# A change to a kernel

A Trainium2 kernel in raw Bass. Each change is traced through the code before it is run; then its result is given, and at the end why.

## The inputs

From the reference program:

~~~python
kernel_name = 'mk_decoder_postln_d2_seqx_r4_792e1f'
~~~

The reference program's inputs, by name, type and shape:

~~~text
x: float32 [8, 256, 256]
ctx_768: float32 [8, 256, 192]
L0_attn_W_qkv: float32 [256, 768]
L0_attn_b_qkv: float32 [768]
L0_attn_W_vconv: float32 [256, 3]
L0_xattn_Wv: float32 [128, 256]
L0_xattn_bv: float32 [128]
L0_xattn_Wt: float32 [128, 192]
L0_xattn_bt: float32 [128]
L0_ffn_w1_w: float32 [1024, 256]
L0_ffn_w1_s: float32 [1024]
L0_ffn_w2_w: float32 [1024, 256]
L0_ffn_w2_s: float32 [1024]
L0_ffn_h1_w: float32 [1024, 1024]
L0_ffn_h1_s: float32 [1024]
L0_ffn_h2_w: float32 [1024, 1024]
L0_ffn_h2_s: float32 [1024]
L0_ffn_w3_w: float32 [256, 1024]
L0_ffn_w3_s: float32 [256]
L1_attn_Wqkv: float32 [768, 256]
L1_attn_bqkv: float32 [768]
L1_attn_Wout: float32 [256, 256]
L1_attn_bout: float32 [256]
L1_attn_proj: float32 [16, 16, 64]
L1_xattn_Wq: float32 [256, 256]
L1_xattn_bq: float32 [256]
L1_xattn_Wk: float32 [192, 256]
L1_xattn_bk: float32 [256]
L1_xattn_Wv: float32 [192, 256]
L1_xattn_bv: float32 [256]
L1_xattn_Wo: float32 [256, 256]
L1_xattn_bo: float32 [256]
L1_ffn_gate_w: float32 [256, 8]
L1_ffn_w1: float32 [8, 256, 1024]
L1_ffn_b1: float32 [8, 1024]
L1_ffn_w2: float32 [8, 1024, 256]
L1_ffn_b2: float32 [8, 256]
~~~

## The kernel

This version passes the check below. Parts that the changes do not touch are left out, as marked.

~~~python
from contextlib import ExitStack
import numpy as np
import concourse.bass as bass
from concourse import mybir
F32 = mybir.dt.float32
F32R = mybir.dt.float32r
U32 = mybir.dt.uint32
ALU = mybir.AluOpType
ACT = mybir.ActivationFunctionType
AX = mybir.AxisListType
P = 128
B, S, D = 8, 256, 256
DC = 192
TT = S // P
NT = B * TT
KC = D // P
CK = DC // 2
HID = 1024
FC = HID // P
NH, DH, M = 16, 16, 64
NE = 8
SB = 512
NSB = B * S // SB
BPS = SB // S
EPS_LN = 1e-5
DELTA = 1e-6
CLAMP = 10000.0
MASKED = -2.0 ** 126
CW = 1024
TOPK = 2
BT = 256
XPB = B * S // BT
NBK = (TOPK * B * S - NE) // BT + NE
NONE = 1 << 20
PAIRS = NH // 2
QUADS = NH // 4
NPIECE = 2 * KC + 2 * FC + 2
BR = BT // P
PAIR = 2
NQ = FC // PAIR
AHEAD = 2
W1C, W2C = KC * HID + FC, FC * D + D
def f(ap):
    return ap.bitcast(F32)
class Line:
    def __init__(self, e, own):
        self.e, self.own, self.n, self.met = e, own, 0, {}
    def wait_ge(self, sem, value):
        if value > self.met.get(id(sem), 0):
            self.e.wait_ge(sem, value)
            self.met[id(sem)] = value
    def mark(self, made):
        made.then_inc(self.own, 1)
        self.n += 1
    def wait_own(self):
        self.wait_ge(self.own, self.n)
class Use:
    def __init__(self, bank, filled, full, drained, turn):
        self.ap, self.filled, self.full, self.drained, self.turn = bank, filled, full, drained, turn
        self.done = turn + 1
def in_rounds(items):
    order = []
    for n, (first, prio, name, args, at) in enumerate(items):
        for step, r in enumerate(range(at) if isinstance(at, int) else at):
            order.append((first + r, prio if isinstance(prio, int) else prio[step], first, n, name, step, args))
    return [x[4:] for x in sorted(order)]
def ab_steps():
    items = [(0, 0, "X", (0,), 1), (5, 0, "RC", (), 1), (0, 0, "WQ", (), 1)]
    items += [(max(0, b - 2), 0, "X", (b,), 1) for b in range(1, B)]
    items += [(4, 0, "P0", (), 1)]
    items += [(1 + b, 1, "A", (b,), 6) for b in range(B)]
    items += [(2, 0, "WB", (), 1)]
    items += [(6 + b, 0, "B", (b,), 7) for b in range(B)]
    return in_rounds(items)
def de_steps():
    items = [(0, 5, "CN", (b,), 1) for b in range(B - BPS, B)]
    for b in range(B):
        d = 4 + PAIRS * b
        e = d + 18
        items.append((d - 4, 5, "XT", (b,), 1))
        items.append((d - 2, 5, "DPRE", (b,), (0, 0, 2)))
        items += [(d - 1 + 2 * i, (3, 2, 4, 3), "QUAD", (b, i), (0, 1, 1, 3)) for i in range(QUADS)]
        items += [(d + 5 + 4 * c, 5, "DDR", (b, c), 1) for c in range(KC)]
        items.append((d + 10, 5, "DFIN", (b,), 4))
        items.append((e - 6, 5, "EPRE", (b,), (0, 1, 2, 7)))
        items += [(e + p, (0, 1, 2), "PAIR", (b, p), (0, 2, 4)) for p in range(PAIRS)]
        items += [(e + 8 + 4 * c, 5, "EDR", (b, c), 1) for c in range(KC)]
        items.append((e + 13, 5, "EFIN", (b,), (0, 1, 2, 4, 4, 5, 7, 8)))
    return in_rounds(items)
def f_steps():
    return in_rounds([(NQ * j + q, 0, "BLK", (j, q), 4 if q == NQ - 1 else 3) for j in range(NBK) for q in range(NQ)])
def g_steps():
    return in_rounds([(b, 0, "SUM", (b,), 3) for b in range(B)])
AB, DE, FS, GS = ab_steps(), de_steps(), f_steps(), g_steps()
def bank_order():
    every, low, held, upper, wide = range(8), range(6), range(6, 8), range(4, 8), range(8, 10)
    out = []
    takes = {("A", 0): "vqk", ("A", 1): "scu", ("A", 2): "p", ("A", 3): "o", ("A", 5): "x",
             ("B", 1): "v", ("B", 2): "n", ("B", 4): "rd", ("B", 6): "x"}
    for name, step, args in AB:
        out += [((name, k, *args), every) for k in takes.get((name, step), "")]
    for s in range(NSB):
        for n in range(4):
            out += [(("C", "g", s, 2 * n + oo, mat), every) for oo in range(2) for mat in range(2)]
        out += [(("C", "h", s, layer, o), every) for layer in range(2) for o in range(FC)]
        out += [(("C", "y", b), every) for b in range(s * BPS, (s + 1) * BPS)]
    for name, step, args in DE:
        if name == "XT":
            out.append((("C", "x", *args), upper))
        elif name == "DPRE":
            out.append((("D", "qkv"[step], *args), upper))
        elif name == "QUAD" and step == 0:
            out.append((("D", "f", *args), wide))
        elif name == "QUAD" and step < 3:
            out.append((("D", "s", *args, step - 1), wide))
        elif name == "QUAD":
            out.append((("D", "a", *args), upper))
        elif name in ("DDR", "EDR"):
            out.append(((name[0], "t", *args), upper))
        elif name == "EPRE" and step:
            out.append((("E", "kqv"[step - 1], *args), upper))
        elif name == "PAIR" and step == 0:
            out.append((("E", "s", *args), wide))
        elif name == "PAIR" and step == 1:
            out += [(("E", "p", *args, i), upper) for i in range(2)]
        elif name == "PAIR" and args[1] % 2:
            out.append((("E", "a", args[0], args[1] // 2), upper))
        elif name in ("DFIN", "EFIN"):
            key = {0: "c", 1: "o", 3: "x", 5: "l", 7: "r"}.get(step)
            out += [((name[0], key, *args), upper)] if key else []
    out += [(("F", "n"), low), (("F", "i"), low), (("F", "x", 0), low)]
    for name, step, (j, q) in FS:
# ... lines 133 to 139 left out
def build(nc, a, out):
    ctx, mid, early, late = ExitStack(), ExitStack(), ExitStack(), ExitStack()
    first_pieces, dw_scope, part, fpart, cpart = (ExitStack() for _ in range(5))
    with ctx:
        def sem(name):
            return ctx.enter_context(nc.semaphore(name))
        def sb(name, shape, dt=F32, scope=ctx, side="left"):
            return scope.enter_context(nc.sbuf_tensor(name, shape, dt, side=side))
        def hilo(name, shape, scope, side="left"):
            return [sb(f"{name}_{n}", shape, F32R, scope, side) for n in ("hi", "lo")]
        def ring(n, make):
            return [make(i) for i in range(n)]
        psum = ctx.enter_context(nc.psum_tensor("bank", [P, 8 * 512], F32))
# ... lines 153 to 155 left out
        for key, group in bank_order():
            stage = "D" if key[:2] == ("C", "x") else key[0]
            if stage in "DF" and stage not in turns_before:
                turns_before[stage] = list(turns)
# ... lines 160 to 170 left out
        iota8 = sb("iota8", [P, NE])
        shares = sb("shares", [P, NT, TOPK])
        before = sb("before", [P, P], F32R)
        ones_r = sb("ones_r", [P, P], F32R)
        seen = sb("seen", [P, NE], F32R)
        codes = sb("codes", [P, NT, TOPK], U32)
        block_no = sb("block_no", [P, NBK])
        row_no = sb("row_no", [P, 1])
        none_t = sb("none", [P, (NE * B * S + BT) // P], U32)
        ln = {k: [(sb(f"ln{k}_stats{i}", [P, TT, 6]), sb(f"ln{k}_mv{i}", [P, TT, 2]), sb(f"ln{k}_rstd{i}", [P, TT]))
                  for i in range(2)] for k in "ABCDE"}
        s_var, s_pow, s_scale, s_x, s_xhi = ({k: sem(f"ln{k}_{n}") for k in "ABCDE" if n != "xhi" or k != "E"}
                                             for n in ("var", "pow", "scale", "x", "xhi"))
        xt_hi = sb("xt_hi", [P, KC, B * S], F32R, mid)
        xt_lo = sb("xt_lo", [P, KC, B * S], F32R, mid)
        resid = ring(3, lambda i: sb(f"resid{i}", [P, TT, D], F32, mid))
        ctx_raw = ring(2, lambda i: sb(f"ctx_raw{i}", [CK, 2, S], F32, mid))
        ctx_t = ring(2, lambda i: hilo(f"ctx{i}", [CK, 2, S], mid))
        stage_room = sb("staging", [P, 2 * KC * 3 * D], F32, mid)
        staging = [stage_room[:, i * KC * 3 * D:(i + 1) * KC * 3 * D] for i in range(2)]
        x_rows = nc.dram_tensor("x_rows", (B * S, D), F32, kind="Internal").ap()
        y_rows = nc.dram_tensor("y_rows", (TOPK * B * S, D), F32, kind="Internal").ap()
        split_qk = ring(2, lambda i: nc.dram_tensor(f"split_qk{i}", (2, 2, 4, 4 * DH, KC * S), F32, kind="Internal").ap())
        slot_codes = nc.dram_tensor("slot_codes", (NE * B * S + BT, 1), U32, kind="Internal").ap()
        def xt(b):
            return [(xt_hi[:, k, b * S:(b + 1) * S], xt_lo[:, k, b * S:(b + 1) * S]) for k in range(KC)]
        def staged(i, source):
            n = int(np.prod(source.shape[1:]))
            return staging[i][0:source.shape[0], 0:n].rearrange("p (a b) -> p a b", a=source.shape[1])
        xraw = ring(2, lambda i: sb(f"xraw{i}", [P, KC, S], F32, early))
        wqkv = hilo("wqkv", [P, KC, 3 * D], early)
        mask_a = sb("mask_a", [P, P], F32, early)
        bqkv = sb("bqkv", [P, 6], F32, early)
        wconv = sb("wconv", [P, KC, 3], F32, early)
        wraw = ring(3, lambda i: sb(f"wraw{i}", [P, CW], F32, first_pieces, "right"))
        wpiece = [hilo("wpiece0", [P, CW], first_pieces, "right")]
        qa = ring(2, lambda i: sb(f"qa{i}", [P, KC, S], F32, early))
        ka = ring(2, lambda i: sb(f"ka{i}", [P, KC, S], F32, early))
        vpad = ring(2, lambda i: sb(f"vpad{i}", [P, KC, S + 2], F32, early))
        uT = ring(2, lambda i: sb(f"uT{i}", [P, KC, S], F32, early))
        cT = ring(2, lambda i: sb(f"cT{i}", [P, KC, S], F32, early))
        utok = ring(2, lambda i: sb(f"utok{i}", [P, TT, D], F32, early))
        ctok = ring(2, lambda i: sb(f"ctok{i}", [P, TT, D], F32, early))
        prob_a = ring(2, lambda i: sb(f"probA{i}", [P, 3 * P], F32, early))
        probt_a = ring(2, lambda i: sb(f"probTA{i}", [P, 3 * P], F32, early))
        small_a = ring(3, lambda i: sb(f"smallA{i}", [P, 16], F32, early))
        ndiag_a = ring(2, lambda i: sb(f"ndiagA{i}", [P, TT, P], F32, early))
        wv_b, wt_b = hilo("bwv", [P, KC, P], early), hilo("bwt", [CK, 2, P], early)
        b_bias = sb("b_bias", [P, 2], F32, early)
        vt = ring(4, lambda i: sb(f"vt{i}", [P, 2, S], F32, early))
        sq = ring(2, lambda i: sb(f"sq{i}", [P, 2, S], F32, early))
        rn = ring(4, lambda i: sb(f"rn{i}", [P, 4], F32, early))
        dgt = ring(2, lambda i: sb(f"dgt{i}", [P, TT, P], F32, early))
        rec = ring(2, lambda i: sb(f"recB{i}", [P, TT, S], F32, early))
        early.close()
        l_ident, l_ab, l_mask, l_wqkv = sem("l_ident"), sem("l_ab"), sem("l_mask"), ring(3, lambda i: sem(f"l_wqkv{i}"))
        l_xt, l_x, l_stage = ring(2, lambda i: sem(f"l_xt{i}")), ring(2, lambda i: sem(f"l_x{i}")), ring(2, lambda i: sem(f"l_stage{i}"))
        l_ctx, l_piece = ring(2, lambda i: sem(f"l_ctx{i}")), ring(3, lambda i: sem(f"l_piece{i}"))
        l_rt, w_empty = sem("l_rt"), sem("w_empty")
        s_xdve, s_xpool, s_wqkv, s_bw, s_before = sem("xdve"), sem("xpool"), sem("wqkv"), sem("bw"), sem("before")
        s_const, s_rtmem, s_none, s_vz = sem("const"), sem("rtmem"), sem("none"), sem("vz")
        s_u, s_conv, s_nm, s_phi = sem("a_u"), sem("a_conv"), sem("a_nm"), sem("a_phi")
        s_ctx, s_rn, s_dg = sem("ctx"), sem("b_rn"), sem("b_dg")
        s_piece = sem("piece")
        scale_a = float(D) ** -0.5
        def third(w, k):
            n = "qkv".index(k) * D
            return w[:, :, n:n + D]
        dw = hilo("dw", [P, KC, 3 * D], dw_scope)
        wpiece += [hilo(f"wpiece{n}", [P, CW], late, "right") for n in (1, 2)]
        hid = ring(2, lambda i: hilo(f"hid{i}", [P, FC, SB], late, "right"))
        hf = ring(2, lambda i: sb(f"hf{i}", [P, SB], F32, late, "right"))
        sg = ring(2, lambda i: sb(f"sg{i}", [P, SB], F32, late, "right"))
        scl = sb("ffn_scales", [P, 4, FC], F32, late, "right")
        s3b = sb("ffn_s3", [P, D], F32, late, "right")
        late.close()
        first_pieces.close()
        l_ffn, s_hid, s_dw = sem("l_ffn"), sem("hid"), sem("dw")
        sbp = lambda name, shape, dt=F32: sb(name, shape, dt, part, "right")
        xd = [sbp(f"xd_{n}", [P, KC, S], F32R) for n in ("hi", "lo")]
        xe = [sbp(f"xe_{n}", [P, KC, S], F32R) for n in ("hi", "lo")]
        v_d = sbp("v_d", [P, TT, NH, 32])
        v_e = ring(2, lambda i: sbp(f"v_e{i}", [P, TT, NH, 32]))
        acc = {k: sbp(f"acc_{k}", [P, 2, S]) for k in "DE"}
        rin2 = {k: sbp(f"rin_{k}", [P, NH]) for k in "DE"}
        ctok2 = {k: sbp(f"ctxtok_{k}", [P, TT, D]) for k in "DE"}
        cT2 = {k: [sbp(f"ctxT_{k}_{n}", [P, KC, S], F32R) for n in ("hi", "lo")] for k in "DE"}
        eq, ek = hilo("eq", [P, KC, D], part, "right"), hilo("ek", [CK, 2, D], part, "right")
        ev, eo = hilo("ev", [CK, 2, D], part, "right"), hilo("eo", [P, KC, D], part, "right")
        ebq, ebk = sbp("ebq", [P, KC]), sbp("ebk", [P, KC])
        ebv, ebo = sbp("ebv", [P, D]), sbp("ebo", [P, D])
        dwo = [sbp(f"dwo_{n}", [P, KC, D], F32R) for n in ("hi", "lo")]
        proj = sbp("proj", [P, PAIRS, P])
        dbias, dbv, dbo = sbp("dbias", [P, 2 * KC]), sbp("dbv", [P, D]), sbp("dbo", [P, D])
        mask_d = sbp("mask_d", [P, 3 * P])
        qk_d = sbp("qkD", [P, KC, 2, S])
        feat = ring(2, lambda i: sbp(f"feat{i}", [P, 2, 2, S]))
        aw = ring(4, lambda i: sbp(f"aw{i}", [P, 2, 3 * P]))
        qk_raw, qk_hi, qk_lo = sbp("qk_raw", [P, KC, S]), sbp("qk_hi", [P, KC, S], F32R), sbp("qk_lo", [P, KC, S], F32R)
        q_e, k_e = ([x[:, i, :].rearrange("p (j s) -> p j s", j=PAIRS) for i in range(2)] for x in (xt_hi, xt_lo))
        top_e = ring(2, lambda i: sbp(f"topE{i}", [P, 2 * TT]))
        low_e = sbp("lowE", [P, 2 * TT])
        shift_e = ring(3, lambda i: sbp(f"shiftE{i}", [P, 2 * TT, S]))
        prob_e = [stage_room[:, i * 4 * S:(i + 1) * 4 * S].rearrange("p (i k s) -> p i k s", i=2, k=TT) for i in range(3)]
        xtf = sbp("xtf", [P, KC, S])
        rt = ring(2, lambda i: sbp(f"route{i}", [P, TT, 13, NE]))
        ridx = ring(2, lambda i: sbp(f"ridx{i}", [P, TT, NE], U32))
        slot = ring(2, lambda i: sbp(f"slot{i}", [P, TT, TOPK], U32))
        both = ring(2, lambda i: sbp(f"both{i}", [P, TT, NE], F32R))
# ... lines 280 to 318 left out
        def product(pe, o, pairs, start=True, stop=True):
            n = len(pairs)
            for i, ((sh, sl), (mh, ml)) in enumerate(pairs):
                pe.e.matmul(o, sl, mh, start=start and i == 0, stop=False)
                pe.e.matmul(o, sh, ml, start=False, stop=False)
                made = pe.e.matmul(o, sh, mh, start=False, stop=stop and i == n - 1)
            return made
        def transposes(pe, parts):
            for dst, src in parts:
                n = src.shape[0]
                made = pe.e.transpose(dst, src, ident[0:n, 0:n])
            return made
        def quarters(ap, tile):
            return [(ap[:, c * S + t * P:c * S + (t + 1) * P], tile[:, t, c * P:(c + 1) * P]) for c in range(KC) for t in range(TT)]
        def ln_stats(dve, fam, b, r):
            stats, mv, rstd = ln[fam][b % 2]
            dve.wait_own()
            for t in range(TT):
                made = dve.e.bn_stats(stats[:, t, :], r[:, t, :])
            dve.mark(made)
            dve.wait_own()
            dve.wait_ge(s_x[fam], b - 1)
            for t in range(TT):
                made = dve.e.bn_aggr(mv[:, t, :], stats[:, t, :])
            dve.mark(made)
            dve.wait_own()
            dve.e.tensor_scalar(rstd[:, :], mv[:, :, 1], EPS_LN, None, ALU.add).then_inc(s_var[fam], 1)
        def ln_pow(pool, fam, b):
            _, _, rstd = ln[fam][b % 2]
            pool.wait_ge(s_const, 1)
            pool.wait_ge(s_var[fam], b + 1)
            pool.e.tensor_tensor(rstd[:, :], rstd[:, :], minus_half[:, 0:TT], ALU.pow).then_inc(s_pow[fam], 1)
        def ln_scale(dve, fam, b):
            _, mv, rstd = ln[fam][b % 2]
            dve.wait_ge(s_pow[fam], b + 1)
            dve.e.scalar_tensor_tensor(out=mv[:, :, 0], in0=mv[:, :, 0], scalar=-1.0, in1=rstd[:, :], op0=ALU.mult,
                                       op1=ALU.mult).then_inc(s_scale[fam], 1)
        def ln_apply(act, fam, k, r):
            _, mv, rstd = ln[fam][k % 2]
            b = k % B
            act.wait_ge(s_scale[fam], k + 1)
            for t in range(TT):
                made = act.e.activation(x_tok[:, b * TT + t, :], r[:, t, :], ACT.Identity, scale=rstd[:, t:t + 1],
                                        bias=mv[:, t, 0:1])
            made.then_inc(s_x[fam], 1)
        def ln_pe(pe, fam, b):
            u = use[fam, "x", b]
            pe.wait_ge(l_ident, 32)
            pe.wait_ge(s_x[fam], b + 1)
            pe.wait_ge(u.drained, u.turn)
            transposes(pe, quarters(u.ap, x_tok[:, b * TT:(b + 1) * TT, :])).then_inc(u.filled, 1)
        def ln_hi(act, fam, b, hi):
            u = use[fam, "x", b]
            act.wait_ge(u.filled, u.full)
            act.e.activation(hi, u.ap[:, :].rearrange("p (c t) -> p c t", c=KC), ACT.Identity).then_inc(s_xhi[fam], 1)
        def ln_lo(dve, fam, b, hi, lo):
            u = use[fam, "x", b]
            dve.wait_ge(s_xhi[fam], b + 1)
            dve.e.tensor_tensor(lo, u.ap[:, :].rearrange("p (c t) -> p c t", c=KC), f(hi), ALU.subtract).then_inc(u.drained, 1)
        def xt_part(x, b):
            return x[:, :, b * S:(b + 1) * S]
        def wait_x(line, b):
            line.wait_ge(*((s_xdve, b + 1) if b < 2 else (s_xpool, b - 1)))
        def wait_xt(line, stage, b):
            u = use[stage, "x", b]
            line.wait_ge(u.drained, u.done)
        def stored(line, n):
            for which in range(2):
                line.wait_ge(w_qk[which], 16 * 8 * ((n + 1 - which) // 2))
        def piece_done(m):
            s, n = divmod(m, NPIECE)
            if n < 4:
                return use["C", "g", s, 2 * n + 1, 1]
            return use["C", "h", s, (n - 4) // FC, (n - 4) % FC] if n < NPIECE - 2 else use["C", "y", s * BPS + BPS - 1]
        def one_hot(line, b):
            r = rt[b % 2]
            oh, idf = r[:, :, 3:5, :], r[:, :, 6, :]
            line.wait_ge(l_rt, 16 * 5)
            line.wait_ge(s_rf, b + 1)
            for t in range(TT):
                for j in range(TOPK):
                    made = line.e.tensor_scalar(oh[:, t, j, :], iota8[:, :], idf[:, t, j:j + 1], None, ALU.is_equal)
            line.mark(made)
            line.wait_own()
            line.e.tensor_tensor(both[b % 2][:, :, :], oh[:, :, 0, :], oh[:, :, 1, :], ALU.add).then_inc(s_rb, 1)
        def set_shares(line, b):
            r = rt[b % 2]
            line.wait_ge(s_rs, b + 1)
            for t in range(TT):
                made = line.e.tensor_scalar(shares[:, b * TT + t, :], r[:, t, 2, 0:TOPK], r[:, t, 5, 3:4], 1.0, ALU.mult, ALU.mult)
            made.then_inc(s_sh, 1)
        def add_seen(line, b):
            u = use["E", "r", b]
            line.wait_ge(u.filled, u.full)
            line.wait_ge(s_seen, b)
            line.wait_ge(s_rb, b + 1)
            line.mark(line.e.tensor_tensor(seen[:, :], f(seen[:, :]), f(both[b % 2][:, 0, :]), ALU.add))
            line.wait_own()
            line.e.tensor_tensor(seen[:, :], f(seen[:, :]), f(both[b % 2][:, 1, :]), ALU.add).then_inc(s_seen, 1)
        def w1_cols(j, q):
            return w1raw[j % 4][:, 0:KC * HID].rearrange("p (k n) -> p k n", k=KC)[:, :, q * PAIR * P:(q + 1) * PAIR * P]
        def w2_cols(j, q):
            return w2raw[j % 4][:, q * PAIR * D:(q + 1) * PAIR * D].rearrange("p (k n) -> p k n", k=PAIR)
        def pool_program(pool):
            def split(pair, raw, done):
                pool.mark(pool.e.tensor_scalar(pair[0], raw, 1.0, 0.0, ALU.mult, ALU.add))
                pool.wait_own()
                pool.e.tensor_tensor(pair[1], raw, f(pair[0]), ALU.subtract).then_inc(done, 1)
            def piece(m):
                pool.wait_ge(l_piece[m % 3], 16 * (m // 3 + 1))
                if m >= 3:
                    old = piece_done(m - 3)
                    pool.wait_ge(old.filled, old.full)
                split([w[:, :] for w in wpiece[m % 3]], wraw[m % 3][:, :], s_piece)
            def context(n):
                pool.wait_ge(l_ctx[n % 2], 16 * (n // 2 + 1))
                if n >= 2:
                    old = use["B", "v", n - 2] if n < B + 2 else use["E", "v", n - 2 - B]
                    pool.wait_ge(old.filled, old.full)
                split([c[:, :, :] for c in ctx_t[n % 2]], ctx_raw[n % 2][:, :, :], s_ctx)
# ... lines 439 to 442 left out
            for name, step, args in AB:
# ... lines 444 to 471 left out
                elif name == "B":
# ... lines 473 to 475 left out
                    elif step == 2:
                        u = use["B", "n", b]
                        pool.wait_ge(u.drained, u.done)
                        pool.e.tensor_tensor(rn[b % 4][:, :], rn[b % 4][:, :], minus_half[:, :], ALU.pow).then_inc(s_rn, 1)
                    elif step == 4:
                        ln_pow(pool, "B", b)
# ... lines 482 to 491 left out
            def add_bias(stage, b, bo, l_bo, n_bo):
                before_it = "C" if stage == "D" else "D"
                old = use[before_it, "x", b]
                pool.wait_ge(l_bo, n_bo)
                pool.wait_ge(s_x[before_it], b + 1)
                pool.wait_ge(old.filled, old.full)
                for t in range(TT):
                    x = x_tok[:, b * TT + t, :]
                    made = pool.e.tensor_tensor(x, x, bo[:, :], ALU.add)
                made.then_inc(s_xb[stage], 1)
# ... lines 502 to 552 left out
            def gather(dst, rows, index, done):
                pool.e.indirect_dma_start(dst, None, rows, bass.IndirectOffsetOnAxis(ap=index, axis=0)).then_inc(done, 16)
            def gather_weights(j):
                pool.wait_ge(s_fw, 1)
                if j >= 4:
                    old = use["F", "h", j - 4, NQ - 1]
                    pool.wait_ge(old.drained, old.done)
                gather(w1raw[j % 4][:, :], a["F_w1"], wrow_i[:, j:j + 1], l_w1[j % 4])
                if j >= 4:
                    old = use["F", "y", j - 4]
                    pool.wait_ge(old.drained, old.done)
                gather(w2raw[j % 4][:, :], a["F_w2"], wrow_i[:, j:j + 1], l_w2[j % 4])
            def gather_x(j):
                pool.wait_ge(s_tok, 1)
                for i in range(2):
                    pool.wait_ge(w_rows[i], 16 * B // 2)
                if j >= 4:
                    old = use["F", "x", j - 4]
                    pool.wait_ge(old.filled, old.full)
                for t in range(BR):
                    gather(xg[j % 4][:, t, :], x_rows, token_i[:, t * NBK + j:t * NBK + j + 1], l_xg[j % 4])
            def split_w(n):
                pool.wait_ge(s_w2hi, n + 1)
                pool.e.tensor_tensor(w2[n % 6][1][:, 1, :], w2_cols(*divmod(n, NQ))[:, 1, :], f(w2[n % 6][0][:, 1, :]),
                                     ALU.subtract).then_inc(s_w2lp, 1)
# ... lines 578 to 607 left out
        def sync_program(sp):
            def load(dst, src, done):
                sp.e.dma_start(dst, src).then_inc(done, 16)
            def piece(m):
                if m >= 3:
                    sp.wait_ge(s_piece, m - 2)
                load(wraw[m % 3][:, :], a["C_w"][m % NPIECE], l_piece[m % 3])
            for name, step, args in AB:
                if name == "X":
                    b, = args
                    if b >= 2:
                        sp.wait_ge(*((s_xdve, b - 1) if b < 4 else (s_xpool, b - 3)))
                    load(xraw[b % 2][:, :, :], a["xT"][:, :, b * S:(b + 1) * S], l_xt[b % 2])
                    if b == 0:
# ... lines 622 to 680 left out
            def stack_heads(b, which):
                n, held = 2 * b + which, split_qk[b % 2][which]
                sp.wait_ge(l_qk[b % 2], 16 * 2 * (b // 2))
                for part, (src, done) in enumerate(((qk_hi, s_qkhi), (qk_lo, s_qklo))):
                    sp.wait_ge(done, n + 1)
                    for r in range(4):
                        if (r // 2 if which else r % 2) == part:
                            for i in range(2):
                                load(held[i, r], f(src[i * 4 * DH:(i + 1) * 4 * DH, :, :]).rearrange("p c s -> p (c s)"), w_qk[which])
                sp.wait_ge(w_qk[which], 16 * 8 * (b + 1))
                if b >= 2:
                    old = use["E", "s", b - 2, PAIRS - 1]
                    sp.wait_ge(old.filled, old.full)
                load(f((q_e if which else k_e)[b % 2]).rearrange("p j s -> p (j s)"),
                     held.rearrange("i r (d j) s -> (i r d) (j s)", j=4), l_qk[b % 2])
            for name, step, args in DE:
# ... lines 697 to 702 left out
                elif name == "EFIN" and step == 4:
                    sp.wait_ge(s_x["E"], b + 1)
                    load(x_rows[b * S:(b + 1) * S, :].rearrange("(t p) d -> p t d", p=P), x_tok[:, b * TT:(b + 1) * TT, :], w_rows[b % 2])
            for i in range(3):
# ... lines 707 to 710 left out
            for name, step, (b,) in GS:
                if step == 2:
                    sp.wait_ge(s_x["C"], B + b + 1)
                    load(out[b * TT:(b + 1) * TT].rearrange("t p d -> p t d"), x_tok[:, b * TT:(b + 1) * TT, :], w_out)
            sp.wait_ge(w_out, 16 * B)
# ... lines 716 to 719 left out
        def tensor_program(pe):
# ... lines 721 to 859 left out
            def drain_heads(stage, b, c):
                u, last = use[stage, "t", b, c], use[stage, "a", b, 2 * c + 1]
                pe.wait_ge(last.drained, last.done)
                pe.wait_ge(u.drained, u.turn)
                into = u.ap[:, :].rearrange("p (t q h) -> p t q h", t=TT, q=2)
                transposes(pe, [(into[:, t, q], acc[stage][:, q, t * P:(t + 1) * P]) for t in range(TT) for q in range(2)]).then_inc(u.filled, 1)
# ... lines 866 to 886 left out
            for name, step, args in DE:
                if name == "XT":
                    ln_pe(pe, "C", *args)
                elif name == "DPRE":
# ... lines 891 to 895 left out
                    if step < 2:
                        for c in range(KC):
                            col = (step * KC + c) * P
                            made = product(pe, u.ap[:, c * S:(c + 1) * S],
                                           [((dw[0][:, i, col:col + P], dw[1][:, i, col:col + P]), (xd[0][:, i, :], xd[1][:, i, :]))
                                            for i in range(KC)])
                    else:
                        for t in range(TT):
                            rows = slice(t * P, (t + 1) * P)
# ... lines 905 to 951 left out
                elif name == "EPRE" and step:
# ... lines 953 to 957 left out
                    if key == "q":
                        wait_xt(pe, "D", b)
                    else:
                        pe.wait_ge(s_ctx, B + b + 1)
                    pe.wait_ge(u.drained, u.turn)
                    for j in range(2):
# ... lines 964 to 968 left out
                        elif key == "k":
                            made = product(pe, u.ap[:, j * S:(j + 1) * S],
                                           [((ek[0][:, i, cols], ek[1][:, i, cols]), (cxh[:, i, :], cxl[:, i, :]))
                                            for i in range(2)])
                        else:
                            made = product(pe, u.ap[:, j * D:(j + 1) * D],
                                           [((cxh[:, i, cols], cxl[:, i, cols]), (ev[0][:, i, :], ev[1][:, i, :]))
# ... lines 976 to 1051 left out
            def block_x(j):
                u = use["F", "x", j]
                pe.wait_ge(l_xg[j % 4], 16 * BR * (j // 4 + 1))
                pe.wait_ge(u.drained, u.turn)
                transposes(pe, [(u.ap[:, c * BT + t * P:c * BT + (t + 1) * P], xg[j % 4][:, t, c * P:(c + 1) * P])
                                for c in range(KC) for t in range(BR)]).then_inc(u.filled, 1)
# ... lines 1058 to 1090 left out
        def scalar_program(act):
            act.wait_ge(s_const, 1)
            act.e.activation(small_a[0][:, 8:12], minus_half[:, :], ACT.Exp)
            for name, step, args in AB:
                if name == "A":
                    b, = args
                    ub = {k: use["A", k, b] for k in "qkvscupo"}
                    if step == 0:
                        act.wait_ge(l_ab, 32)
                        for k in "vqk":
# ... lines 1101 to 1104 left out
                            elif k == "v":
                                act.wait_ge(s_conv, b - 1)
                            else:
                                old = use["A", "s", b - 2]
                                act.wait_ge(old.filled, old.full)
                            for c in range(KC):
                                dst = vpad[b % 2][:, c, 1:S + 1] if k == "v" else (qa if k == "q" else ka)[b % 2][:, c, :]
                                made = act.e.activation(dst, u.ap[:, c * S:(c + 1) * S], ACT.Identity,
                                                        bias=bqkv[:, which * KC + c:which * KC + c + 1])
# ... lines 1114 to 1125 left out
                        if b >= 2:
                            old = use["A", "o", b - 2]
                            act.wait_ge(old.filled, old.full)
                        act.e.activation(ctok[b % 2][:, :, :], ub["c"].ap[:, :].rearrange("p (t d) -> p t d", t=TT),
                                         ACT.Identity).then_inc(ub["c"].drained, 1)
                        act.wait_ge(ub["u"].filled, ub["u"].full)
                        act.e.activation(utok[b % 2][:, :, :], ub["u"].ap[:, :].rearrange("p (t d) -> p t d", t=TT),
                                         ACT.Identity).then_inc(ub["u"].drained, 1)
                    elif step == 2:
                        u = ub["p"]
                        act.wait_ge(u.filled, u.full)
                        if b >= 2:
                            old = use["A", "o", b - 2]
                            act.wait_ge(old.filled, old.full)
                        act.e.activation(probt_a[b % 2][:, :], u.ap[:, 0:3 * P], ACT.Identity).then_inc(s_phi, 1)
                    elif step == 4:
                        ln_apply(act, "A", b, resid[b % 2])
                    elif step == 5:
                        ln_hi(act, "A", b, xt_part(xt_hi, b))
                elif name == "B":
                    b, = args
                    u = use["B", "v", b]
                    if step == 1:
                        halves = [(u.ap[:, i * S:(i + 1) * S], b_bias[:, i:i + 1]) for i in range(2)]
                        act.wait_ge(l_ident, 32)
                        act.wait_ge(u.filled, u.full)
                        if b >= 2:
                            old = use["B", "n", b - 2]
                            act.wait_ge(old.filled, old.full)
                        for i, (ps, bias) in enumerate(halves):
                            act.e.activation(sq[b % 2][:, i, :], ps, ACT.Square, bias=bias)
                        if b >= 4:
                            old = use["B", "d", b - 4]
                            act.wait_ge(old.filled, old.full)
                        for i, (ps, bias) in enumerate(halves):
                            made = act.e.activation(vt[b % 4][:, i, :], ps, ACT.Identity, bias=bias)
                        made.then_inc(u.drained, 1)
                    elif step == 3:
                        act.wait_ge(l_ident, 32)
                        act.wait_ge(s_rn, b + 1)
                        if b >= 2:
                            old = use["B", "r", b - 2]
                            act.wait_ge(old.filled, old.full)
                        for t in range(TT):
                            made = act.e.activation(dgt[b % 2][:, t, :], ident[:, :], ACT.Identity, scale=rn[b % 4][:, TT + t:TT + t + 1])
                        made.then_inc(s_dg, 1)
                    elif step == 4:
                        u = use["B", "r", b]
                        act.wait_ge(u.filled, u.full)
                        act.wait_ge(s_var["B"], b - 1)
                        for t in range(TT):
                            made = act.e.activation(rec[b % 2][:, t, :], u.ap[:, 0:S], ACT.Identity, scale=rn[b % 4][:, t:t + 1])
                        made.then_inc(u.drained, 1)
                    elif step == 5:
                        ln_apply(act, "B", b, resid[2])
                    elif step == 6:
                        ln_hi(act, "B", b, xt_part(xt_hi, b))
            for s in range(NSB):
                act.wait_ge(l_ffn, 32)
                for n in range(4):
                    for b in range((s - 1) * BPS, s * BPS) if s and n == 0 else ():
                        ln_apply(act, "C", b, resid[b % 3])
                    for oo in range(2):
                        o = 2 * n + oo
                        u = use["C", "g", s, o, 0]
                        act.wait_ge(u.filled, u.full)
                        if o >= 2 or s:
                            old = use["C", "g", *divmod(s * FC + o - 2, FC), 1]
                            act.wait_ge(old.drained, old.done)
                        act.e.activation(sg[o % 2][:, :], u.ap[:, :], ACT.Silu, scale=scl[:, 0, o:o + 1]).then_inc(u.drained, 1)
                for layer in range(2):
                    for o in range(FC):
                        u = use["C", "h", s, layer, o]
                        act.wait_ge(u.filled, u.full)
                        act.wait_ge(s_hid, (s * 3 + 1 + layer) * FC + o - 1)
                        act.e.activation(hf[o % 2][:, :], u.ap[:, :], ACT.Gelu, scale=scl[:, 2 + layer, o:o + 1]).then_inc(u.drained, 1)
            def keep_sums(stage, b, i):
                u = use[stage, "a", b, i]
                act.wait_ge(u.filled, u.full)
                if b or i >= 2:
                    old = use[stage, "t", *divmod(b * KC + i // 2 - 1, KC)]
                    act.wait_ge(old.filled, old.full)
                act.e.activation(acc[stage][:, i % 2, :], u.ap[:, 0:S], ACT.Identity).then_inc(u.drained, 1)
            def finish(stage, step, b):
                if step == 0:
                    u = use[stage, "c", b]
                    act.wait_ge(u.filled, u.full)
                    if b:
                        old = use[stage, "o", b - 1]
                        act.wait_ge(old.filled, old.full)
                    act.e.activation(cT2[stage][0][:, :, :], u.ap[:, :].rearrange("p (c s) -> p c s", c=KC),
                                     ACT.Identity).then_inc(s_cthi[stage], 1)
                elif step == 2:
                    ln_apply(act, stage, b, resid[b % 2 if stage == "D" else 2])
            for name, step, args in DE:
                if name == "CN":
                    b, = args
                    ln_apply(act, "C", b, resid[b % 3])
                elif name == "XT":
                    b, = args
                    if b:
                        old = use["D", "v", b - 1]
                        act.wait_ge(old.filled, old.full)
                    ln_hi(act, "C", b, xd[0][:, :, :])
                elif name == "DPRE" and step < 2:
                    b, = args
                    u = use["D", "qk"[step], b]
                    act.wait_ge(l_db, 80)
                    act.wait_ge(u.filled, u.full)
# ... lines 1235 to 1304 left out
            def split_w(n):
                j, q = divmod(n, NQ)
                act.wait_ge(l_w1[j % 4], 16 * (j // 4 + 1))
                if n >= 4:
                    old = use["F", "h", *divmod(n - 4, NQ)]
                    act.wait_ge(old.filled, old.full)
                act.e.activation(w1[n % 4][0][:, :, :], w1_cols(j, q), ACT.Identity).then_inc(s_w1hi, 1)
                act.wait_ge(l_w2[j % 4], 16 * (j // 4 + 1))
                act.wait_ge(s_y, n - 5)
                act.e.activation(w2[n % 6][0][:, :, :], w2_cols(j, q), ACT.Identity).then_inc(s_w2hi, 1)
            def block_x(j):
                u = use["F", "x", j]
                act.wait_ge(u.filled, u.full)
                if j >= 2:
                    old = use["F", "h", j - 2, NQ - 1]
                    act.wait_ge(old.filled, old.full)
                act.e.activation(xgt[j % 2][0][:, :, :], u.ap[:, :].rearrange("p (c t) -> p c t", c=KC), ACT.Identity).then_inc(s_xghi, 1)
# ... lines 1322 to 1339 left out
            for name, step, (b,) in GS:
                if step == 2:
                    ln_apply(act, "C", B + b, x_tok[:, b * TT:(b + 1) * TT, :])
        def vector_program(dve):
            def x_split(b):
                raw = xraw[b % 2]
                hi, lo = (x[:, :, b * S:(b + 1) * S] for x in (xt_hi, xt_lo))
                dve.wait_ge(l_xt[b % 2], 16 * (b // 2 + 1))
                dve.mark(dve.e.tensor_copy(hi, raw[:, :, :]))
                dve.wait_own()
                dve.e.tensor_tensor(lo, raw[:, :, :], f(hi), ALU.subtract).then_inc(s_xdve, 1)
            def w_split(pair, raw, done):
                dve.mark(dve.e.tensor_copy(pair[0], raw))
                dve.wait_own()
                dve.e.tensor_tensor(pair[1], raw, f(pair[0]), ALU.subtract).then_inc(done, 1)
            for name, step, args in AB:
# ... lines 1356 to 1364 left out
                elif name == "A":
                    b, = args
                    ub = {k: use["A", k, b] for k in "qkvscupo"}
                    small = small_a[b % 3]
                    mx, nmx, den, rin = (small[:, 2 * j:2 * j + 2] for j in range(4))
                    if step == 0:
                        vp, u_t, c_t = vpad[b % 2], uT[b % 2], cT[b % 2]
                        for c in range(KC):
                            dve.wait_ge(s_u, KC * b + c + 1)
                            if b >= 2:
                                old = use["A", "c", b - 2]
                                dve.wait_ge(old.filled, old.full)
                            dve.mark(dve.e.scalar_tensor_tensor(out=c_t[:, c, :], in0=vp[:, c, 0:S], scalar=wconv[:, c, 0:1],
                                                                in1=u_t[:, c, :], op0=ALU.mult, op1=ALU.add))
                            dve.wait_own()
                            made = dve.e.scalar_tensor_tensor(out=c_t[:, c, :], in0=vp[:, c, 1:S + 1], scalar=wconv[:, c, 1:2],
                                                              in1=c_t[:, c, :], op0=ALU.mult, op1=ALU.add)
                        made.then_inc(s_conv, 1)
                    elif step == 1:
                        u = ub["s"]
                        dve.wait_ge(u.filled, u.full)
                        dve.e.tensor_reduce(mx[:, 0:1], u.ap[:, 0:P], AX.X, ALU.max)
                        dve.mark(dve.e.tensor_reduce(mx[:, 1:2], u.ap[:, P:3 * P], AX.X, ALU.max))
                        dve.wait_own()
                        dve.e.tensor_scalar(nmx, mx, -scale_a, None, ALU.mult).then_inc(s_nm, 1)
                    elif step == 2:
                        u = ub["p"]
                        dve.wait_ge(l_ident, 32)
                        dve.wait_ge(s_phi, b + 1)
                        if b >= 2:
                            old = use["A", "o", b - 2]
                            dve.wait_ge(old.filled, old.full)
                        dve.e.scalar_tensor_tensor(out=ndiag_a[b % 2][:, :, :], in0=u.ap[:, :].rearrange("p (t k) -> p t k", t=TT)[:, :, 0:P],
                                                   scalar=-1.0, in1=ident[:, None, :].to_broadcast([P, TT, P]), op0=ALU.mult,
                                                   op1=ALU.mult).then_inc(u.drained, 1)
                        dve.wait_ge(ub["s"].drained, ub["s"].done)
                        dve.mark(dve.e.reciprocal(rin, den))
                    elif step == 3:
                        u, r = ub["o"], resid[b % 2]
                        dve.wait_own()
                        dve.wait_ge(u.filled, u.full)
                        dve.wait_ge(l_x[b % 2], 16 * (b // 2 + 1))
                        dve.wait_ge(s_x["A"], b - 1)
                        for t in range(TT):
                            made = dve.e.scalar_tensor_tensor(out=r[:, t, :], in0=u.ap[:, t * D:(t + 1) * D], scalar=rin[:, t:t + 1],
                                                              in1=x_tok[:, b * TT + t, :], op0=ALU.mult, op1=ALU.add)
                        made.then_inc(u.drained, 1)
                        dve.wait_ge(u.drained, u.done)
                        ln_stats(dve, "A", b, r)
                    elif step == 4:
                        ln_scale(dve, "A", b)
                    elif step == 5:
                        ln_lo(dve, "A", b, xt_part(xt_hi, b), xt_part(xt_lo, b))
                elif name == "B":
                    b, = args
                    rnb, recb, r = rn[b % 4], rec[b % 2], resid[2]
                    if step == 2:
                        u = use["B", "n", b]
                        dve.wait_ge(u.filled, u.full)
                        dve.e.tensor_copy(rnb[:, :], u.ap[:, 0:4]).then_inc(u.drained, 1)
                    elif step == 4:
                        ur, ud = use["B", "r", b], use["B", "d", b]
                        dve.wait_ge(ur.drained, ur.done)
                        dve.wait_ge(ud.filled, ud.full)
                        dve.e.scalar_tensor_tensor(out=recb[:, :, :], in0=recb[:, :, :], scalar=1e8,
                                                   in1=ud.ap[:, :].rearrange("p (t s) -> p t s", t=TT), op0=ALU.min,
                                                   op1=ALU.mult).then_inc(ud.drained, 1)
                        dve.wait_ge(ud.drained, ud.done)
                        dve.wait_ge(s_x["A"], b + 1)
                        dve.wait_ge(s_x["B"], b)
                        dve.mark(dve.e.tensor_tensor(r[:, :, :], recb[:, :, :], x_tok[:, b * TT:(b + 1) * TT, :], ALU.add))
                        ln_stats(dve, "B", b, r)
                    elif step == 5:
                        ln_scale(dve, "B", b)
                    elif step == 6:
                        ln_lo(dve, "B", b, xt_part(xt_hi, b), xt_part(xt_lo, b))
            def into_hidden(s, part, o, done):
                hi, lo = hid[part % 2]
                if part == 1:
                    old = use["C", "h", s - 1, 1, FC - 1] if s else None
                elif part == 2:
                    old = use["C", "h", s, 0, FC - 1]
                else:
                    old = use["C", "y", s * BPS - 1] if s else None
                if old:
                    dve.wait_ge(old.filled, old.full)
                dve.wait_ge(done.drained, done.done)
                dve.mark(dve.e.tensor_copy(hi[:, o, :], hf[o % 2][:, :]))
                dve.wait_own()
                dve.e.tensor_tensor(lo[:, o, :], hf[o % 2][:, :], f(hi[:, o, :]), ALU.subtract).then_inc(s_hid, 1)
            wait_xt(dve, "B", B - 1)
            for s in range(NSB):
                seqs = range(s * BPS, (s + 1) * BPS)
                dve.wait_ge(l_ffn, 32)
                for n in range(4):
                    for b in range((s - 1) * BPS, s * BPS) if s and n == 0 else ():
                        ln_scale(dve, "C", b)
                    for oo in range(2):
                        o = 2 * n + oo
                        gate, up = use["C", "g", s, o, 0], use["C", "g", s, o, 1]
                        dve.wait_ge(up.filled, up.full)
                        dve.wait_ge(gate.drained, gate.done)
                        dve.e.scalar_tensor_tensor(out=hf[o % 2][:, :], in0=up.ap[:, :], scalar=scl[:, 1, o:o + 1], in1=sg[o % 2][:, :],
                                                   op0=ALU.mult, op1=ALU.mult).then_inc(up.drained, 1)
                        into_hidden(s, 0, o, up)
                for layer in range(2):
                    for o in range(FC):
                        into_hidden(s, 1 + layer, o, use["C", "h", s, layer, o])
                if s == 0:
                    dve.wait_ge(l_stage[0], 32)
                    w_split([w[:, :, :] for w in dw], staged(0, a["D_w"]), s_dw)
                for b in seqs:
                    u, r = use["C", "y", b], resid[b % 3]
                    dve.wait_ge(u.filled, u.full)
                    dve.wait_ge(s_x["C"], b - 2)
                    for t in range(TT):
                        made = dve.e.tensor_tensor(r[:, t, :], u.ap[:, t * D:(t + 1) * D], s3b[:, :], ALU.mult)
                    made.then_inc(u.drained, 1)
                    dve.wait_ge(u.drained, u.done)
                    dve.wait_ge(s_x["B"], b + 1)
                    dve.mark(dve.e.tensor_tensor(r[:, :, :], r[:, :, :], x_tok[:, b * TT:(b + 1) * TT, :], ALU.add))
                    ln_stats(dve, "C", b, r)
            def values(stage, b, v, bias, last):
                u = use[stage, "v", b]
                if last:
                    dve.wait_ge(last.filled, last.full)
                dve.wait_ge(s_vone, 4)
                dve.wait_ge(u.filled, u.full)
                for t in range(TT):
                    made = dve.e.tensor_tensor(v[:, t, :, 0:DH], u.ap[:, t * D:(t + 1) * D].rearrange("p (h d) -> p h d", d=DH),
                                               bias[:, :].rearrange("p (h d) -> p h d", d=DH), ALU.add)
                made.then_inc(u.drained, 1)
# ... lines 1497 to 1517 left out
            def finish(stage, step, b):
# ... lines 1519 to 1524 left out
                elif step == 1:
                    u, r = use[stage, "o", b], resid[b % 2 if stage == "D" else 2]
                    dve.wait_ge(u.filled, u.full)
                    dve.wait_ge(s_xb[stage], b + 1)
                    dve.wait_ge(s_x["C"], B)
                    dve.wait_ge(s_x[stage], b - 1 if stage == "D" else b)
                    dve.e.tensor_tensor(r[:, :, :], u.ap[:, :].rearrange("p (t d) -> p t d", t=TT), x_tok[:, b * TT:(b + 1) * TT, :],
                                        ALU.add).then_inc(u.drained, 1)
# ... lines 1533 to 1536 left out
            for name, step, args in DE:
# ... lines 1538 to 1541 left out
                elif name == "DPRE" and step == 2:
                    b, = args
                    dve.wait_ge(l_db, 80)
                    values("D", b, v_d, dbv, use["D", "a", b - 1, QUADS - 1] if b else None)
                elif name == "QUAD" and step in (1, 2):
                    b, i = args
# ... lines 1548 to 1561 left out
                elif name == "EPRE" and step == 3:
                    b, = args
                    dve.wait_ge(l_eb, 64)
                    values("E", b, v_e[b % 2], ebv, use["E", "a", b - 2, QUADS - 1] if b >= 2 else None)
                elif name == "PAIR" and step == 0:
                    b, p = args
# ... lines 1568 to 1684 left out
            def split_w(n):
                j, q = divmod(n, NQ)
                dve.wait_ge(s_w1hi, n + 1)
                dve.e.tensor_tensor(w1[n % 4][1][:, :, :], w1_cols(j, q), f(w1[n % 4][0][:, :, :]), ALU.subtract).then_inc(s_w1lo, 1)
                dve.wait_ge(s_w2hi, n + 1)
                dve.e.tensor_tensor(w2[n % 6][1][:, 0, :], w2_cols(j, q)[:, 0, :], f(w2[n % 6][0][:, 0, :]),
                                    ALU.subtract).then_inc(s_w2lo, 1)
            def block_x(j):
                u = use["F", "x", j]
                dve.wait_ge(s_xghi, j + 1)
                dve.e.tensor_tensor(xgt[j % 2][1][:, :, :], u.ap[:, :].rearrange("p (c t) -> p c t", c=KC), f(xgt[j % 2][0][:, :, :]),
                                    ALU.subtract).then_inc(u.drained, 1)
# ... lines 1697 to 1719 left out
            for name, step, (b,) in GS:
                if step == 0:
                    dve.wait_ge(l_yc[b], 32)
                    dve.wait_ge(s_x["E"], b + 1)
                    dve.wait_ge(s_sh, B)
                    for k in range(TOPK):
# ... lines 1726 to 1736 left out
        def _(e):
            tensor_program(Line(e, own["pe"]))
        @block.scalar
        def _(e):
            scalar_program(Line(e, own["act"]))
        @block.vector
        def _(e):
            vector_program(Line(e, own["dve"]))
        @block.gpsimd
        def _(e):
            pool_program(Line(e, own["pool"]))
        @block.sync
        def _(e):
            sync_program(Line(e, None))
def kernel(**inputs):
    import concourse.bacc as _bacc
    from concourse.bass_utils import run_bass_kernel_spmd as _run
    g = {k: np.asarray(v) for k, v in inputs.items()}
    def rows(w, n=P):
        return w.reshape(w.shape[0] // n, n, *w.shape[1:]).swapaxes(0, 1)
    def cols(v):
        return v.reshape(-1, P).T
    def wide(v):
        return np.broadcast_to(v, (P, v.shape[0]))
# ... lines 1761 to 1812 left out
    nc = _bacc.Bacc("TRN2", target_bir_lowering=False, num_devices=1)
    arrays = {f"in_{k}": np.ascontiguousarray(v) for k, v in laid.items()}
    aps = {k: nc.dram_tensor(f"in_{k}", arrays[f"in_{k}"].shape, mybir.dt.from_np(arrays[f"in_{k}"].dtype),
                             kind="ExternalInput").ap() for k in laid}
    out = nc.dram_tensor("out_x", (NT, P, D), F32, kind="ExternalOutput").ap()
# ... lines 1818 to 1821 left out
~~~

## The check

Each version is built for the chip and then run in the instruction-level simulator with its race detector on. The run must end, and the outputs must be finite and agree with the reference within bounds. A version can fail by a data race, a semaphore race, a deadlock, NaN or inf, wrong values, a read of memory that it has not written, or a refusal by the build. The simulator fills memory that was never written with NaN and refuses most reads of bytes that still belong to an earlier tile. The race detector takes semaphore waits and drains, with what follows from them, as order. Queue order serves between TensorE's matmuls and transposes, except in the row-tile case below; on another engine it does not order a compute instruction's write after an earlier compute instruction's read, whatever the distance. It also counts as data races, when nothing orders them, two engines on one PSUM bank and 32-partition quadrant, reads included; two matmuls from different row tiles of one tiling mode into one bank and quadrant; and two Pool instructions in which different Q7 cores both read or both write the same 16 partitions, the cores being counted from each operand's start partition. A wait on an engine's compute instruction covers its earlier compute instructions. Most reads of SBUF or PSUM bytes last written under another tensor's name are refused, padding included.

## Change 1, to the kernel above

~~~diff
--- before.py
+++ after.py
@@ -70,7 +70,8 @@
     items += [(4, 0, "P0", (), 1)]
     items += [(1 + b, 1, "A", (b,), 6) for b in range(B)]
     items += [(2, 0, "WB", (), 1)]
-    items += [(6 + b, 0, "B", (b,), 7) for b in range(B)]
+    items += [(6 + b, 0, "B", (b,), 7) if b < B - 3 else
+              (6 + b, (0, 0, 0, 3, 0, 0, 4), "B", (b,), (0, 1, 2, 2, 3, 4, 4)) for b in range(B)]
     return in_rounds(items)
 def de_steps():
     items = [(0, 5, "CN", (b,), 1) for b in range(B - BPS, B)]
~~~

### Trace

1. The single hunk is in `ab_steps()`. For b = 0..4 (`b < B - 3`, B = 8) the "B" item keeps first round 6 + b, priority 0 and offsets 0..6. For b = 5, 6, 7 the offsets become (0, 1, 2, 2, 3, 4, 4) and the priorities (0, 0, 0, 3, 0, 0, 4). It touches the `AB` order used by every engine program, and the bank turns that `bank_order` derives from `AB`. No buffer, shape, semaphore or operand is new.

2. New rounds, from `order.append((first + r, prio..., first, n, name, step, args))` followed by sorting on round, priority, then first:
   - b = 3 (first 9): steps 4, 5, 6 at 13, 14, 15.
   - b = 4 (first 10): steps 3, 4, 5, 6 at 13, 14, 15, 16, all priority 0.
   - b = 5 (first 11): steps 2, 3, 4, 5, 6 at 13, 13 (priority 3), 14, 15, 15 (priority 4).
   - b = 6 (first 12): steps 3, 4, 5, 6 at 14, 15, 16, 16.
   - b = 7 (first 13): steps 3, 4, 5, 6 at 15, 16, 17, 17.

   Within one b the steps still ascend. Across b, the relation between 4 and 5 shifts by one round from step 3 on.

3. Does step 3 moved earlier still find its `dgt` slot free? Act waits `old = use["B", "r", b - 2]` filled. For b = 5, r of b = 3 is taken at round 13 priority 0, before round 13 priority 3. For b = 6, r of 4 is at round 14 priority 0, before priority 3. For b = 7, r of 5 is at round 14, before 15. `act.wait_ge(s_rn, b + 1)` is fed by step 2 of the same b, earlier in the same round. These close on the sort key.

4. Does `rec[b % 2]` on Act at step 4 hold? It waits `s_var["B"], b - 1`. For b = 5 that is 4, given by b = 3's `ln_stats` at round 13. For b = 6 it is 5, from b = 4 at round 14; for b = 7 it is 6, from b = 5 at round 14. No backward dependence here.

5. Does `rn[b % 4]` survive? Its writer is step 2, whose rounds are unchanged. The last reader of the older slot is Act at step 4 of b - 4, which DVE has waited for by `dve.wait_ge(ur.drained, ur.done)` in that step. For b = 7 that is b = 3 at round 13, before round 15.

6. The residual `resid[2]` is one buffer, shared by every b of stage B. DVE at step 4 runs:
   `dve.wait_ge(s_x["B"], b)`
   then writes `r`, then calls `ln_stats(dve, "B", b, r)`. The wait requires that `ln_apply` of b - 1 has read `r`. First trip, b = 0: value 0, no wait. Middle trip, b = 4: value 4, DVE step 4 at round 14; b = 3's step 5 is at round 14 with first 9 < 10, so DVE issues `ln_scale` for 3 first. That closes.

7. Trip b = 5: the wait is for 5, at round 14. Who raises `s_x["B"]` from 4 to 5? Only `ln_apply(act, "B", b, resid[2])` at Act's step 5 with b = 4, in round 15. It first waits `act.wait_ge(s_scale[fam], k + 1)`, that is `s_scale["B"] >= 5`. That increment comes from `ln_scale(dve, "B", b)` at DVE's step 5 with b = 4, also round 15. DVE's program has B(5) step 4 at round 14, before B(4) step 5 at round 15.

8. Can DVE pass otherwise? `Line.wait_ge` skips only values already met; the largest `s_x["B"]` value waited for before is 4, at b = 4. So the wait for 5 is really issued. Priority does not help: both steps have priority 0, and the round compares first. DVE's queue is in order, so `ln_scale` for 4 cannot go ahead. DVE waits on Act, and Act waits on a later DVE instruction: a cycle independent of timing.

9. The later boundaries: b = 6 step 4 is at round 15 with b = 5 step 5 at round 15, first 11 < 12, so it would be fine; b = 7 step 4 is at 16 with b = 6 step 5 at 16, likewise. Only the 4/5 boundary mixes the two schedules.

10. Another inversion: step 6 of b = 5 (round 15) precedes step 6 of b = 4 (round 16). DVE's `ln_lo` for 5 waits `s_xhi["B"] >= 6`, reached only after Act's `ln_hi` for 4. Act gets there without DVE unless the bank turn interferes; the allocator is left out and no claim is made. It lies after the cycle of step 7 anyway.

11. Weighing: nothing before round 14 is disturbed, the tensor program's left-out lines cannot raise `s_scale["B"]` as its increment is printed only in `ln_scale`, and the cycle is met on every schedule. The forecast is that the run stops in stage B with DVE waiting on `s_x["B"]` for 5 and Act on `s_scale["B"]` for 5.

Verdict before the run: it deadlocks (chance of passing: 2 in 100).

### Result

The version deadlocked.

~~~text
DeadlockException: Deadlock detected!
simulate(): machine quiescent with 27 timeline(s) still parked — deadlock:
  core 0 I-10011: parked on SemWait { wait: SyncWait { sync_type: semaphore, id: 181, ant_name: Some("b_rn"), wait_mode: sem_ge_imm, wait_value: Some(7), wait_reg: None }, receive_overhead_ns: 8 }
  core 0 I-12289: parked on SemWait { wait: SyncWait { sync_type: semaphore, id: 140, ant_name: Some("lnB_x"), wait_mode: sem_ge_imm, wait_value: Some(5), wait_reg: None }, receive_overhead_ns: 7 }
[cut]
~~~

## Trying a fix

Steps 7 and 8 found it: `lnB_x` for 5 is DVE's B(5) step 4. `b_rn` for 7 is Act's B(6) step 3, behind DVE's blocked B(6) step 2. Bringing only B(4)'s steps 5 and 6 forward cures both this and step 10's inversion. The message is cut.

~~~diff
--- before.py
+++ after.py
@@ -71,5 +71,5 @@
     items += [(1 + b, 1, "A", (b,), 6) for b in range(B)]
     items += [(2, 0, "WB", (), 1)]
-    items += [(6 + b, 0, "B", (b,), 7) if b < B - 3 else
+    items += [(6 + b, 0, "B", (b,), 7 if b < B - 4 else (0, 1, 2, 3, 4, 4, 5)) if b < B - 3 else
               (6 + b, (0, 0, 0, 3, 0, 0, 4), "B", (b,), (0, 1, 2, 2, 3, 4, 4)) for b in range(B)]
     return in_rounds(items)
~~~

B(4) step 5 moves to round 14, ahead of B(5) step 4 by its first round. B(4) step 6 moves to round 15 at priority 0, ahead of B(5) step 6 at priority 4. Each printed B step then ascends in b, and the last three keep their compressed rounds. Bank turns are derived anew from `AB`; the left-out allocator and tensor lines are the remaining risk, but the printed waits all point backward, so a pass is likely. Chance of passing: 88 in 100.

The patched version passed the check.

The pass confirms that moving B(4)'s steps 5 and 6 forward together cures the deadlock; the patched version was not run on a chip. The wait itself stays and no wait is added. Four sequences instead of three now have compressed offsets, and `resid[2]` stays single, so B(5)'s residual write still waits for B(4)'s `ln_apply`.

## Why change 1 failed

The deciding rule is in-order issue: the Trainium skill's TensorE page gives ScalarE and VectorE strict FIFO queues, so an instruction behind a blocked wait cannot release that wait. In the first kernel both B(5) step 4 and B(4) step 5 stood at round 15, where first 10 sorts before 11. That tie-break kept the release of the single `resid[2]` ahead of the wait for it. A chip would hang too; not run.

The trace in hindsight. Steps 7 and 8 decided it and hold.

Step 11 is false in two places. "Act on `s_scale["B"]` for 5": Act likely stops earlier, at B(6) step 3 in round 14, before it can reach B(4) step 5. "nothing before round 14 is disturbed": B(5) step 3 moved from round 14 to 13. Step 2's "shifts by one round from step 3 on" is also false for step 6, whose offset falls from 6 to 4, a shift of two rounds.

Step 3 placed step 2 before step 3 correctly but did not connect B(6)'s `s_rn` wait with DVE being parked before its B(6) step 2.

Step 10 left the inverted step 6 of b = 5 and 4 open, on left-out bank lines. The patched version removes that inversion, so its pass does not settle the question.

To carry over. When steps are moved in a shared round schedule, compare each wait with the place of the steps that lead to its release in every in-order queue, and look first at the boundary between old and new offsets. Find the first blocked wait on each engine.
